# Neighbour masking and group tags moved from VectorE onto TensorE in the first graph layer, with finer buffer-release semaphores

A Trainium2 kernel in raw Bass, reviewed for correctness before it was run.

## The reference

~~~python
import numpy as np
import jax
import jax.numpy as jnp
def _softmax(x, axis=-1):
    return jax.nn.softmax(x, axis=axis)
def _gelu(x):
    return jax.nn.gelu(x, approximate=True)
def _silu(x):
    return jax.nn.silu(x)
def _sigmoid(x):
    return jax.nn.sigmoid(x)
def _layernorm(x, axis=-1, eps=1e-05):
    m = jnp.mean(x, axis=axis, keepdims=True)
    v = jnp.var(x, axis=axis, keepdims=True)
    return (x - m) / jnp.sqrt(v + eps)
def _scatter_add(tgt, idx, src, axis=0):
    return tgt.at[idx].add(src)
def _segment_sum(src, seg, n):
    return jax.ops.segment_sum(src, seg, n)
kernel_name = 'mk_adj_resnorm_d4_adj_r2_2a14a9'
def setup_inputs(seed: int=0):
    np.random.seed(seed)
    _w = jnp.asarray
    def _rec_inputs():
        import jax
        import jax.numpy as jnp
        _gk = jax.random.key(seed)
        x = -0.001547 + 1.001 * jax.random.normal(jax.random.fold_in(_gk, 1), (16, 512, 64), jnp.float32)
        _w = (1.0 + jnp.arange(512, dtype=jnp.float32)) ** (-0.5)
        _w = _w / _w.mean()
        _pij = jnp.clip(0.015625 * _w[:, None] * _w[None, :], 0.0, 1.0)
        _a = jax.random.uniform(jax.random.fold_in(_gk, 2), (16, 512, 512)) < _pij
        _a = jnp.logical_or(_a, jnp.swapaxes(_a, -1, -2))
        _af = _a.astype(jnp.float32)
        adj = _af
        _nm = jnp.ones((16, 512), dtype=bool)
        nodemask = _nm
        return (x, adj, nodemask)
    x, adj, nodemask = _rec_inputs()
    def _L0_gnn_setup():
        import jax, jax.numpy as jnp
        import numpy as np
        B, N, C, H = (8, 256, 64, 128)
        T, K = (10, 2)
        TAUS = (0.25, 0.5, 0.75)
        WTS = (0.25, 0.5, 0.25)
        EPS_GIN = 0.0
        AVG_DEG = 32.0
        key = jax.random.key(seed)
        ks = jax.random.split(key, 6)
        x = jax.random.normal(ks[0], (B, N, C), jnp.float32)
        u = jax.random.uniform(ks[1], (B, N, N))
        a = u < AVG_DEG / N
        adj = jnp.maximum(a, jnp.swapaxes(a, 1, 2)).astype(jnp.float32)
        mask = jax.random.bernoulli(ks[2], 0.9, (B, N))
        W1 = jax.random.normal(ks[3], (C, H), jnp.float32) / np.float32(np.sqrt(C))
        b1 = jnp.zeros((H,), jnp.float32)
        W2 = jax.random.normal(ks[4], (H, C), jnp.float32) / np.float32(np.sqrt(H))
        b2 = jnp.zeros((C,), jnp.float32)
        return {'x': x, 'adj': adj, 'mask': mask, 'W1': W1, 'b1': b1, 'W2': W2, 'b2': b2}
    _L0_gnn_all = _L0_gnn_setup()
    _L0_gnn_in = {k: v for k, v in _L0_gnn_all.items() if k in ('W1', 'b1', 'W2', 'b2')}
    del _L0_gnn_all
    def _L1_gnn_setup():
        import jax, jax.numpy as jnp
        import numpy as np
        B, N, F, U = (16, 1024, 64, 64)
        key = jax.random.key(seed)
        k1, k2, k3 = jax.random.split(key, 3)
        node_features = jax.random.normal(k1, (B, N, F), dtype=jnp.float32)
        adjacency_matrix = (jax.random.uniform(k2, (B, N, N)) < 0.01).astype(jnp.float32)
        kernel = jax.random.normal(k3, (F, U), dtype=jnp.float32) * (1.0 / np.sqrt(F))
        return {'node_features': node_features, 'adjacency_matrix': adjacency_matrix, 'kernel': kernel}
    _L1_gnn_all = _L1_gnn_setup()
    _L1_gnn_in = {k: v for k, v in _L1_gnn_all.items() if k in ('kernel',)}
    del _L1_gnn_all
    def _L2_gnn_setup():
        import jax, jax.numpy as jnp
        import numpy as np
        B, L, C, OUT = (32, 512, 64, 64)
        BN_EPS = 1e-05
        key = jax.random.key(seed)
        kH, kA, kW = jax.random.split(key, 3)
        H = jax.random.normal(kH, (B, L, C), dtype=jnp.float32)
        A = jax.random.uniform(kA, (B, L, L), dtype=jnp.float32)
        gamma = jnp.ones((C,), jnp.float32)
        beta = jnp.zeros((C,), jnp.float32)
        W = jax.random.normal(kW, (C, OUT), dtype=jnp.float32) * 0.05
        b = jnp.zeros((OUT,), jnp.float32)
        return {'H': H, 'A': A, 'gamma': gamma, 'beta': beta, 'W': W, 'b': b}
    _L2_gnn_all = _L2_gnn_setup()
    _L2_gnn_in = {k: v for k, v in _L2_gnn_all.items() if k in ('gamma', 'beta', 'W', 'b')}
    del _L2_gnn_all
    def _L3_gnn_setup():
        import jax, jax.numpy as jnp
        import numpy as np
        B, N, H = (4, 2048, 64)
        key = jax.random.key(seed)
        ks = jax.random.split(key, 12)
        s = 1.0 / np.sqrt(H)
        h = jax.random.normal(ks[0], (B, N, H), dtype=jnp.float32)
        A = jax.random.uniform(ks[1], (B, N, N), dtype=jnp.float32)
        W1 = jax.random.normal(ks[2], (H, H), dtype=jnp.float32) * s
        b1 = jnp.zeros((H,), dtype=jnp.float32)
        W2 = jax.random.normal(ks[3], (H, H), dtype=jnp.float32) * s
        b2 = jnp.zeros((H,), dtype=jnp.float32)
        W_ih = jax.random.normal(ks[4], (3 * H, H), dtype=jnp.float32) * s
        b_ih = jnp.zeros((3 * H,), dtype=jnp.float32)
        W_hh = jax.random.normal(ks[5], (3 * H, H), dtype=jnp.float32) * s
        b_hh = jnp.zeros((3 * H,), dtype=jnp.float32)
        return {'h': h, 'A': A, 'W1': W1, 'b1': b1, 'W2': W2, 'b2': b2, 'W_ih': W_ih, 'b_ih': b_ih, 'W_hh': W_hh, 'b_hh': b_hh}
    _L3_gnn_all = _L3_gnn_setup()
    _L3_gnn_in = {k: v for k, v in _L3_gnn_all.items() if k in ('W1', 'b1', 'W2', 'b2', 'W_ih', 'b_ih', 'W_hh', 'b_hh')}
    del _L3_gnn_all
    return {'x': x, 'adj': adj, 'nodemask': nodemask, 'L0_gnn_W1': _L0_gnn_in['W1'], 'L0_gnn_b1': _L0_gnn_in['b1'], 'L0_gnn_W2': _L0_gnn_in['W2'], 'L0_gnn_b2': _L0_gnn_in['b2'], 'L1_gnn_kernel': _L1_gnn_in['kernel'], 'L2_gnn_gamma': _L2_gnn_in['gamma'], 'L2_gnn_beta': _L2_gnn_in['beta'], 'L2_gnn_W': _L2_gnn_in['W'], 'L2_gnn_b': _L2_gnn_in['b'], 'L3_gnn_W1': _L3_gnn_in['W1'], 'L3_gnn_b1': _L3_gnn_in['b1'], 'L3_gnn_W2': _L3_gnn_in['W2'], 'L3_gnn_b2': _L3_gnn_in['b2'], 'L3_gnn_W_ih': _L3_gnn_in['W_ih'], 'L3_gnn_b_ih': _L3_gnn_in['b_ih'], 'L3_gnn_W_hh': _L3_gnn_in['W_hh'], 'L3_gnn_b_hh': _L3_gnn_in['b_hh']}
def reference(x, adj, nodemask, L0_gnn_W1, L0_gnn_b1, L0_gnn_W2, L0_gnn_b2, L1_gnn_kernel, L2_gnn_gamma, L2_gnn_beta, L2_gnn_W, L2_gnn_b, L3_gnn_W1, L3_gnn_b1, L3_gnn_W2, L3_gnn_b2, L3_gnn_W_ih, L3_gnn_b_ih, L3_gnn_W_hh, L3_gnn_b_hh):
    import jax
    import jax.numpy as jnp
    def _L0_gnn_ref(x, adj, mask, W1, b1, W2, b2):
        import jax, jax.numpy as jnp
        import numpy as np
        B, N, C, H = (8, 256, 64, 128)
        T, K = (10, 2)
        TAUS = (0.25, 0.5, 0.75)
        WTS = (0.25, 0.5, 0.25)
        EPS_GIN = 0.0
        AVG_DEG = 32.0
        Bc, Nc, Cc = x.shape
        eye = jnp.eye(Nc, dtype=bool)
        adj_ = jnp.where(eye, 1.0, adj)
        neigh = (adj_ > 0) & ~eye
        ni = neigh.astype(jnp.int32)
        rank = jnp.cumsum(ni, axis=-1) - ni
        nb = ni.sum(-1)
        skip = jnp.where(nb > T, (nb + K - 1) // K, 1)
        skip = jnp.maximum(skip, 1)
        sk = skip[:, :, None]
        rem = neigh & (sk > 1) & (rank % sk == sk - 1) & mask[:, :, None]
        rem = rem | jnp.swapaxes(rem, 1, 2)
        adj_d = jnp.where(rem, 0.0, adj_)
        nd = adj_d > 0
        vals = jnp.where(nd[..., None], x[:, None, :, :], jnp.inf)
        s = jnp.sort(vals, axis=2)
        nv = nd.sum(2)
        agg = jnp.zeros_like(x)
        for tau, w in zip(TAUS, WTS):
            pos = jnp.asarray(tau, x.dtype) * jnp.maximum(nv - 1, 0).astype(x.dtype)
            lo = jnp.floor(pos).astype(jnp.int32)
            hi = jnp.ceil(pos).astype(jnp.int32)
            frac = (pos - lo.astype(x.dtype))[..., None]
            idx_lo = jnp.broadcast_to(lo[:, :, None, None], (Bc, Nc, 1, Cc))
            idx_hi = jnp.broadcast_to(hi[:, :, None, None], (Bc, Nc, 1, Cc))
            v_lo = jnp.take_along_axis(s, idx_lo, axis=2)[:, :, 0, :]
            v_hi = jnp.take_along_axis(s, idx_hi, axis=2)[:, :, 0, :]
            agg = agg + jnp.asarray(w, x.dtype) * (v_lo + frac * (v_hi - v_lo))
        agg = jnp.where(nv[..., None] > 0, agg, 0.0)
        out = (1.0 + EPS_GIN) * x + agg
        h = jax.nn.relu(out @ W1 + b1)
        y = h @ W2 + b2
        return y * mask[..., None].astype(y.dtype)
    def _L1_gnn_ref(node_features, adjacency_matrix, kernel):
        import jax, jax.numpy as jnp
        import numpy as np
        B, N, F, U = (16, 1024, 64, 64)
        n = adjacency_matrix.shape[-1]
        adj = adjacency_matrix + jnp.eye(n, dtype=adjacency_matrix.dtype)
        row_sum = jnp.sum(adj, axis=-1)
        d_inv_sqrt = jnp.where(row_sum > 0, row_sum ** (-0.5), 0.0)
        norm_adj = d_inv_sqrt[:, :, None] * adj * d_inv_sqrt[:, None, :]
        transformed = jnp.einsum('bnf,fu->bnu', node_features, kernel)
        out = jnp.einsum('bnm,bmu->bnu', norm_adj, transformed)
        return jax.nn.relu(out)
    def _L2_gnn_ref(H, A, gamma, beta, W, b):
        import jax, jax.numpy as jnp
        import numpy as np
        B, L, C, OUT = (32, 512, 64, 64)
        BN_EPS = 1e-05
        batch, l, c = H.shape
        Hf = H.reshape(batch * l, c)
        mean = Hf.mean(axis=0)
        var = jnp.mean((Hf - mean) ** 2, axis=0)
        Hn = ((Hf - mean) * jax.lax.rsqrt(var + BN_EPS) * gamma + beta).reshape(batch, l, c)
        d = A.sum(axis=2)
        A_norm = jnp.sqrt(d)[:, :, None] * A * jax.lax.rsqrt(d)[:, None, :]
        A_hat = jnp.eye(l, dtype=A.dtype) - A_norm
        X = Hn @ W + b
        out = jnp.einsum('bij,bjo->bio', A_hat, X)
        return jax.nn.leaky_relu(out, negative_slope=0.01)
    def _L3_gnn_ref(h, A, W1, b1, W2, b2, W_ih, b_ih, W_hh, b_hh):
        import jax, jax.numpy as jnp
        import numpy as np
        B, N, H = (4, 2048, 64)
        m = jax.nn.relu(jnp.einsum('bnh,hk->bnk', h, W1) + b1)
        m = jax.nn.relu(jnp.einsum('bnh,hk->bnk', m, W2) + b2)
        msg = jax.nn.relu(jnp.einsum('bij,bjh->bih', A, m))
        gi = jnp.einsum('bnh,gh->bng', msg, W_ih) + b_ih
        gh = jnp.einsum('bnh,gh->bng', h, W_hh) + b_hh
        i_r, i_z, i_n = jnp.split(gi, 3, axis=-1)
        h_r, h_z, h_n = jnp.split(gh, 3, axis=-1)
        r = jax.nn.sigmoid(i_r + h_r)
        z = jax.nn.sigmoid(i_z + h_z)
        n = jnp.tanh(i_n + r * h_n)
        return (1.0 - z) * n + z * h
    x = _layernorm(x + _L0_gnn_ref(x, adj, nodemask, L0_gnn_W1, L0_gnn_b1, L0_gnn_W2, L0_gnn_b2), axis=-1)
    x = _layernorm(x + _L1_gnn_ref(x, adj, L1_gnn_kernel), axis=-1)
    x = _layernorm(x + _L2_gnn_ref(x, adj, L2_gnn_gamma, L2_gnn_beta, L2_gnn_W, L2_gnn_b), axis=-1)
    x = _layernorm(x + _L3_gnn_ref(x, adj, L3_gnn_W1, L3_gnn_b1, L3_gnn_W2, L3_gnn_b2, L3_gnn_W_ih, L3_gnn_b_ih, L3_gnn_W_hh, L3_gnn_b_hh), axis=-1)
    return x
_drawn_inputs = setup_inputs
def setup_inputs(seed=0):
    import zlib
    import numpy as np
    out = dict(_drawn_inputs(seed))
    spreads = {'L0_gnn_b1': (0.0, 0.1),
     'L0_gnn_b2': (0.0, 0.1),
     'L2_gnn_gamma': (1.0, 0.2),
     'L2_gnn_beta': (0.0, 0.1),
     'L2_gnn_b': (0.0, 0.1),
     'L3_gnn_b1': (0.0, 0.1),
     'L3_gnn_b2': (0.0, 0.1),
     'L3_gnn_b_ih': (0.0, 0.62),
     'L3_gnn_b_hh': (0.0, 0.745)}
    factors = {}
    for name, (base, spread) in spreads.items():
        noise = np.random.default_rng([zlib.crc32(name.encode()), seed]).standard_normal(out[name].shape)
        drawn = base * np.exp(spread * noise) if base else spread * noise
        out[name] = jnp.asarray(drawn.astype(out[name].dtype))
    for name, factor in factors.items():
        out[name] = (out[name] * factor).astype(out[name].dtype)
    return out
~~~

## The kernel before

This version passed the check below.

Parts that the change does not touch are left out, as marked.

~~~python
from contextlib import ExitStack
import concourse.bass as bass
from concourse import mybir
ALU = mybir.AluOpType
ACT = mybir.ActivationFunctionType
DT = mybir.dt
F32, F16, BF16, U16, I16, I32, U8 = DT.float32, DT.float16, DT.bfloat16, DT.uint16, DT.int16, DT.int32, DT.uint8
B, N, C, H = 16, 512, 64, 128
P = 128
NT = N // P
PAIRS = B // 2
G = 16
SPAN = N // G
WORD = 16
NH = N // WORD
K = 6
TRIM, KEEP = 10, 2
QW = (0.25, 0.5, 0.25)
EPS = 1e-5
SLOTS = 4
CW = 8
GROUPS = C // 8
STEEP = 64.0
TAUS = 3
FIRST, TAG = 0x7F80, 0x7C
DEEP = 6
HOT = 3
LEAD = (0, 4, 9, 14, 22)
SUM_AT = (4, 5, 6, 4)
LATE = LEAD[NT]
STEP = [LATE + n for n in (0, 1, 2, 4, 6, 7, 9, 11, 13, 14, 15, 17, 19, 21)]
UNITS = K * GROUPS
TURNS = K + K // 2
ORDER = (0, 4, 1, 5, 2, 6, 3, 7)
ROW_GROUP = (1, 1, 3, 3, 0, 0, 2, 2)
ROW_SLOT = (0, 1, 0, 1, 0, 1, 0, 1)
TURN_ORDER = (K, 0, K + 1, K + 2, 1, 2, 3, 4, 5)
FIELDS = (("sel_a", 256, F16), ("upper", 256, BF16), ("group_id", 512, F16), ("first_tag", 512, BF16),
          ("sum_to", 4 * 32, F32), ("one_u", 32, U16), ("ones_b", 1, BF16), ("sel_f", 64, BF16), ("eq_bias", 1, F32))
CONSTS = sum(n for _, n, _ in FIELDS)
def fields(t):
    at, views = 0, {}
    for name, n, dt in FIELDS:
        views[name] = t[:, at:at + n] if dt == F32 else t[:, at:at + n].bitcast(dt)
        at += n
    return views
def comparators(n):
# ... lines 48 to 64 left out
def staying(t, p, d):
    m = (d + p) // (2 * p)
    blocks = t.rearrange("q a (m t w) -> q a m t w", t=2, w=p)
    return blocks[:, :, 0:m, 0, :], blocks[:, :, N // (2 * p) - m:, 1, :]
def wait(eng, sem, value):
    if not isinstance(value, int) or value > 0:
        eng.wait_ge(sem, value)
# ... lines 72 to 89 left out
def build(nc, x_in, adj_in, mask_in, w0a, b0a, w0b, b0b, k1, gamma, beta, w2, b2,
          w3a, b3a, w3b, b3b, w_ih, b_ih, w_hh, b_hh, out):
    ctx = ExitStack()
    with ctx:
        def sb(name, shape, dt):
            return ctx.enter_context(nc.sbuf_tensor(name, shape, dt))
        def sem(name):
            return ctx.enter_context(nc.semaphore(name))
        parts_d = nc.dram_tensor("parts_d", [2, B, C, N], F16, kind="Internal").ap()
        adjt_d = nc.dram_tensor("adjt_d", [B, P, NT, N], BF16, kind="Internal").ap()
        xt_d = nc.dram_tensor("xt_d", [B, C, N], F32, kind="Internal").ap()
        consts_d = nc.dram_tensor("consts_d", [P, CONSTS], F32, kind="Internal").ap()
        x_all = sb("x_all", [P, NT, B, C], F32)
        ident = sb("ident", [P, P], F32)
        identb = sb("identb", [P, P], BF16)
        identh = sb("identh", [P, P], F16)
        minus = sb("minus", [P, P], BF16)
        rowsum = sb("rowsum", [P, B, NT], F32)
        mask_t = sb("mask_t", [P, NT, B], F32)
        stage_w = sb("stage_w", [P, 5, C], F32)
        ones_row = sb("ones_row", [1, P], F32)
        w0a_s = sb("w0a_s", [2 * C, H], F32)
        w0a_x = sb("w0a_x", [C, H], F32)
        b0a_s = sb("b0a_s", [H, 1], F32)
        w0b_s = sb("w0b_s", [H, C], F32)
        b0b_s = sb("b0b_s", [1, C], F32)
        k1_s = sb("k1_s", [C, C], F32)
# ... lines 117 to 128 left out
        with ExitStack() as bank_ctx:
            ring_pair = bank_ctx.enter_context(nc.psum_tensor("ring", [P, 2, 512], F32))
            bcast = bank_ctx.enter_context(nc.psum_tensor("bcast", [P, 3, 512], F32))
            rows = [bank_ctx.enter_context(nc.psum_tensor(f"rows{i}", [P, 512], F32)) for i in range(2)]
            found_bank = bank_ctx.enter_context(nc.psum_tensor("found_bank", [P, 512], F32))
# ... lines 134 to 137 left out
        bank = [ctx.enter_context(nc.psum_tensor(f"bank{i}", [P, 2, 512], F32)) for i in range(SLOTS)]
        sort_ctx = ExitStack()
        with sort_ctx:
            def ss(name, shape, dt):
                return sort_ctx.enter_context(nc.sbuf_tensor(name, shape, dt))
# ... lines 143 to 153 left out
            perm_2 = ss("perm_2", [P, PAIRS, 2, N // 2], F16)
            twos = sum(1 for step in steps if step[0] == 1)
            place = ss("place", [P, N], F32)
            mask_u = ss("mask_u", [B, N], U8)
            mask_f = ss("mask_f", [B, N], F32)
            stage = parts[:, :, :, :].rearrange("p s a n -> p (s a n)").bitcast(F32)
            made_of = fields(stage[:, 0:CONSTS])
            at_i = stage[:, 4096:4104].bitcast(I32)
            at_f = stage[:, 4104:4112]
            column, shift = delta[:, 0:512], swap[:, 0, 0:512]
            slot = swap[:, 1, :].bitcast(F32)[:, 0:4 * 32]
            column_f, fine_f, part_f = (delta[:, 512 + P * n:512 + P * n + P] for n in range(3))
            shrink = ss("shrink", [P, PAIRS], F32)
        outer = sb
        first_ctx = ExitStack()
        def sb(name, shape, dt):
            return first_ctx.enter_context(nc.sbuf_tensor(name, shape, dt))
        consts = sb("consts", [P, CONSTS], F32)
        views = fields(consts[:, :])
        upper, sel_a, sel_f, one_u, eq_bias = (views[n] for n in ("upper", "sel_a", "sel_f", "one_u", "eq_bias"))
        group_id, first_tag = (views[n].rearrange("p (g c) -> p g c", c=C) for n in ("group_id", "first_tag"))
        sum_to = views["sum_to"].rearrange("p (g c) -> p g c", c=32)
        ones_b = views["ones_b"][:, 0:1]
        below = sb("below", [P, TAUS, G * C], BF16)
        table = sb("table", [P, 2, 2 * GROUPS, C], F16)
        late = sb("late", [P, 4, G * C], U16)
        change, first = late[:, 0:3, :], late[:, 3, :].bitcast(BF16)
        adj_f = late[:, :, :].rearrange("p a n -> p (a n)").bitcast(F32).rearrange("p (t n) -> p t n", t=NT)
        first_at = sb("first_at", [P, G * C], BF16)
        adj_b = sb("adj_b", [P, NT, N], BF16)
        neigh_t = sb("neigh_t", [P, NT, N], BF16)
        apart_of = sb("apart_of", [P, 2, N], F16)
        drop1, kept_t = adj_b, neigh_t
        small = sb("small", [P, 16, NT], F32)
        small_u = sb("small_u", [P, 4, NT], U16)
        mult3 = sb("mult3", [P, NT, 3], U16)
        low3 = sb("low3", [P, NT, 3], U16)
        frac3 = sb("frac3", [P, NT, 3], U16)
# ... lines 192 to 247 left out
        bn_s = sb("bn_s", [C, 4], F32)
        w2f_s = sb("w2f_s", [C + 1, C], F32)
        root = sb("root", [P, B, NT], F32)
        inv_root = sb("inv_root", [P, B, NT], F32)
        last_mom = sb("last_mom", [P, 2, B, NT], F32)
        last_dev = sb("last_dev", [P, B, NT], F32)
        names = """x_loaded w_loaded const cdone xT_ps xT_ev step_done stay_done swap_ready swap_used parts_ready
            parts_out rank_ready rankT_ps rankT_ev mask_ready mT_ps adj_loaded adjb_ready adjT_ps adjT_ev adj_out
            first_picked size_picked sums_ps sums_ev perm_made twos_done stage_ready stage_out consts_in neighT_ready nb_ps middle_ready apart_ready cnt_ps drop_ready rs_ps kept_made kept_ready nv_ps nv_read member_ready cw_ps cw_ev
            tile_read cnt_read mask_used idx_ready idxT_ps idxT_ev table_in adjl_in bc_ps place_ps
            odd_in hot_ready row_ps prod_by_act prod_by_dve found_ps nb_read sum_ev xt_out span_ready unspan_clear unspan_in x_t_in x1T_ps x1T_ev gcn_ev h_ps h_ev y_ps z_ready
            sd_ready x1_ready tr_ps split_ready g_ps dve_chain out_done sp_passed pe_passed w23_ready wT_ps
            l1_done bT_ps bn_read bn_var bn_dev bn_shift b2f_ps w2f_ready roots2 cur_ready xt_ps xt_ev lin_ps
            cut_ready agg_ps var_ready dev_ready x3_ready ht_ps ht_ev m1_ps m1_ev m2_ps cut2_ready msg_ps msg_ev
            gate_ps rz_ready cand_ready new_ready graph_done last_var last_dev_ready tile_done""".split()
        S = {n: sem(n) for n in names}
        fine_in = [sem(f"fine_in{n}") for n in range(4)]
        adjs_in = [sem(f"adjs_in{q}") for q in range(SLOTS)]
        block = ctx.enter_context(nc.Block())
        flat = "p a b -> p (a b)"
# ... lines 268 to 275 left out
        def _(sp):
# ... lines 277 to 293 left out
            sp.wait_ge(S["stage_ready"], 1)
            sp.dma_start(consts_d, stage[:, 0:CONSTS]).then_inc(S["stage_out"], 16)
            sp.wait_ge(S["xT_ev"], PAIRS)
            for h in range(2):
                sp.dma_start(xt_d.rearrange("(a h) c n -> h c a n", h=2)[h], keys[0][C * h:C * h + C]).then_inc(S["xt_out"], 16)
            sp.wait_ge(S["span_ready"], 1)
            sp.wait_ge(S["unspan_clear"], 1)
            for h in range(2):
                for g8 in range(GROUPS):
                    for i in range(2):
                        to, at = sum_rows(g8) + 16 * i + 4 * (g8 % 4), C * h + 32 * i + 4 * g8
                        sp.dma_start(unspan[to:to + 4, :, h], span_of[at:at + 4, :]).then_inc(S["unspan_in"], 16)
            for s in range(2):
                sp.wait_ge(S["parts_ready"], s + 1)
# ... lines 308 to 335 left out
            def body(b, l, d):
                if d is not None:
                    if d:
                        hold(sp, S["h_ps"], d, S["sp_passed"])
                    sp.dma_start(x_t[:, :], xt_d[d]).then_inc(S["x_t_in"], 16)
                if l is not None:
                    if l:
                        hold(sp, S["row_ps"], l * UNITS, S["sp_passed"])
                    for q in range(4):
                        for s in range(2):
                            sp.dma_start(table[32 * q:32 * q + 32, s, :, 16 * q:16 * q + 16],
                                         parts_d[s, l].rearrange("(g q) (a e) -> q a g e", q=4, e=16)[q]).then_inc(S["table_in"], 16)
                    place_fine(l)
                if d is not None:
                    if d:
                        hold(sp, S["g_ps"], d * NT, S["sp_passed"])
                    hold(sp, S["adj_out"], 16 * d + 16, S["sp_passed"])
                    sp.dma_start(adj_l[:, :, :], adjt_d[d]).then_inc(S["adjl_in"], 16)
                if b is not None and b + 1 < B:
                    hold(sp, S["mask_used"], NT * b + NT, S["sp_passed"])
# ... lines 356 to 375 left out
        def _(g):
            n = [0]
            def made(ins):
                ins.then_inc(S["const"], 1)
                n[0] += 1
# ... lines 381 to 400 left out
            made(g.iota(column_f, [[1, 8], [0, 16]], base=0, channel_multiplier=0, allow_small_or_imprecise_dtypes=True))
            made(g.iota(fine_f, [[0, 8], [1, 16]], base=0, channel_multiplier=0, allow_small_or_imprecise_dtypes=True))
            here()
            g.drain().then_inc(S["cdone"], 1)
            made(g.memset(unspan[:, :, :, :], 0.0))
            here()
            g.drain().then_inc(S["unspan_clear"], 1)
            g.wait_ge(S["parts_out"], 64)
            made(g.memset(below[:, :, (G - 1) * C:], 1.0))
            made(g.memset(first_at[:, (G - 1) * C:], 0.0))
            made(g.memset(table[:, :, :, :], 0.0))
            here()
            g.drain().then_inc(S["cdone"], 1)
            g.wait_ge(S["rankT_ev"], PAIRS)
            g.wait_ge(S["swap_ready"], len(steps))
            made(g.memset(fine_rows[:, :, :], 1.0))
            here()
            g.drain().then_inc(S["cdone"], 1)
        @block.tensor
        def _(pe):
# ... lines 421 to 469 left out
                for i in range(NT):
                    for j in range(NT):
                        ins = mm(nb_sum[:, i:i + 1], neigh_t[:, j, P * i:P * i + P], ones_b[:, :], start=(j == 0), stop=(j == NT - 1))
                ins.then_inc(S["nb_ps"], 1)
            def count_up(b, i):
                if i == 1:
                    pe.wait_ge(S["nb_read"], b + 1)
                if i >= 2:
                    pe.wait_ge(S["apart_ready"], NT * b + i - 1)
                for j in range(NT):
                    ins = mm(ring[i % 2][:, P * j:N], neigh_t[:, j, P * i:P * i + P], upper[:, 0:N - P * j], start=(j == 0), stop=(j == NT - 1))
                ins.then_inc(S["cnt_ps"], 1)
            def both_ways(b, j):
                if j == 0:
                    pe.wait_ge(S["apart_ready"], NT * b + NT)
                    pe.wait_ge(S["drop_ready"], NT * b + NT)
                if j >= 2:
                    pe.wait_ge(S["kept_made"], NT * b + j - 1)
                mm(ring[j % 2][:, :], identb[:, :], neigh_t[:, j, :], start=True, stop=False)
                mm(ring[j % 2][:, :], minus[:, :], drop1[:, j, :], start=False, stop=False)
# ... lines 490 to 506 left out
            def spread(l, u):
# ... lines 508 to 510 left out
                if u >= behind:
                    pe.wait_ge(S["hot_ready"], UNITS * l + u - behind + 1)
                for h in range(2):
                    r = 32 * (2 * h + g8 // 4)
                    ins = mm(to[:, h, :], sel_a[r:r + 32, at:at + P], idx_t[r:r + 32, k, :], start=True, stop=True, tile_position=(r, 0))
                ins.then_inc(S["bc_ps"], 1)
            def away(l, u):
                k, g8 = unit(u)
# ... lines 519 to 522 left out
                if u == GROUPS:
                    pe.wait_ge(S["odd_in"], 256 * l + 256)
                if u >= 2:
                    wait_evicted(pe, S["prod_by_act"], S["prod_by_dve"], l, u - 2)
                r = 32 * ROW_GROUP[g8]
                mm(rows[u % 2][:, :], sel_f[r:r + 32, :], fine_rows[r:r + 32, 2 * k + ROW_SLOT[g8], :], start=True, stop=False,
                   tile_position=(r, 0), skip_group_check=True)
            def lookup(l, u):
                k, g8 = unit(u)
                if u == 0:
                    pe.wait_ge(S["table_in"], 128 * l + 128)
                pe.wait_ge(S["hot_ready"], UNITS * l + u + 1)
                for h in range(2):
                    for s in range(2):
                        ins = mm(rows[u % 2][C * h:C * h + C, :], table[:, s, GROUPS * h + g8, :], hot[:, u % HOT, h, :], start=False, stop=(s == 1),
                                 skip_group_check=True)
                ins.then_inc(S["row_ps"], 1)
            def total(l, m):
                if m == 0 and l:
                    pe.wait_ge(S["sum_ev"], l)
                wait_evicted(pe, S["prod_by_act"], S["prod_by_dve"], l, 4 * m + 3)
                for u in range(4 * m, 4 * m + 4):
                    g8 = unit(u)[1]
                    to = sum_rows(g8)
                    mm(found_bank[to:to + 32, :], sum_to[:, g8 % 4, :], prod[:, u % DEEP, :], start=(m == 0), stop=(u >= UNITS - 4),
                       skip_group_check=True).then_inc(S["found_ps"], 1)
            def dense_first(d):
                pe.wait_ge(S["sum_ev"], d + 1)
                if d:
                    pe.wait_ge(S["z_ready"], 3 * d)
                pe.wait_ge(S["sums_ev"], 2 * NT * min(d + 3, B))
                pe.wait_ge(S["x_t_in"], 16 * d + 16)
                mm(dense_bank[:, :], w0a_s[:, :], sum_t[:, :], start=True, stop=False)
                mm(dense_bank[:, :], w0a_x[:, :], x_t[:, :], start=False, stop=True).then_inc(S["h_ps"], 1)
            def dense_second(d):
                pe.wait_ge(S["h_ev"], d + 1)
                for i in range(NT):
                    mm(dense_bank[:, C * i:C * i + C], hid_t[:, P * i:P * i + P], w0b_s[:, :], start=True, stop=False)
                    ins = mm(dense_bank[:, C * i:C * i + C], ones_row[:, :], b0b_s[:, :], start=False, stop=True)
                ins.then_inc(S["y_ps"], 1)
            def dense_turn(d):
                hold(pe, S["x1_ready"], d + 1, S["pe_passed"])
                for i in range(NT):
                    ins = tp(dense_bank[0:C, P * i:P * i + P], pre[:, i, :], ident[:, :])
                ins.then_inc(S["x1T_ps"], 1)
            def dense_third(d):
                pe.wait_ge(S["x1T_ev"], d + 1)
                for i in range(NT):
                    ins = mm(dense_bank[:, C * i:C * i + C], feat_t[:, P * i:P * i + P], k1_s[:, :], start=True, stop=True)
                ins.then_inc(S["tr_ps"], 1)
            def dense_last(d):
                pe.wait_ge(S["split_ready"], d + 1)
                pe.wait_ge(S["adjl_in"], 16 * d + 16)
                for i in range(NT):
                    for s in range(3):
# ... lines 578 to 583 left out
            def turn_idx(b):
                pe.wait_ge(S["idx_ready"], b + 1)
                for u, k in enumerate(TURN_ORDER):
                    if u >= 2:
                        pe.wait_ge(S["idxT_ev"], TURNS * b + u - 1)
                    for i in range(NT):
                        if k < K:
                            ins = tp(rows[u % 2][:, :].bitcast(F16)[:, P * i:P * i + P], idx[:, i, k, :, :, :].rearrange("p b d e -> p (b d e)"), identh[:, :])
                        else:
                            ins = tp(rows[u % 2][:, :].bitcast(BF16)[:, P * i:P * i + P], idx_b[:, i, P * (k - K):P * (k - K) + P], identb[:, :])
                    ins.then_inc(S["idxT_ps"], 1)
                    if u == 3:
                        spread(b, 0)
                    if u == 6:
                        spread(b, 1)
            def sum_first(b, i):
                pe.wait_ge(S["first_picked"], NT * b + i + 1)
                wait(pe, S["sums_ev"], 2 * (NT * b + i))
                plane = picked[:, 3].bitcast(BF16)
                for g in range(G - 1):
                    ins = mm(first_sum.rearrange("p (k c) -> p k c", k=TAUS), identb[:, :], plane[:, :, C * g:C * g + C], start=(g == 0), stop=(g == G - 2),
                             skip_group_check=True)
                ins.then_inc(S["sums_ps"], 1)
            def sum_size(b, i):
                pe.wait_ge(S["size_picked"], NT * b + i + 1)
                plane, total_of = picked[:, 0].bitcast(F16), size_sum.rearrange("p (k c) -> p k c", k=TAUS)
                for g in range(G - 1):
                    ins = mm(total_of, identh[:, :], plane[:, :, C * g:C * g + C], start=(g == 0), stop=(g == G - 2), skip_group_check=True)
                ins.then_inc(S["sums_ps"], 1)
            def select(b, l):
# ... lines 614 to 803 left out
        def _(act):
# ... lines 805 to 807 left out
            for a in range(PAIRS):
                act.wait_ge(S["xT_ps"], a + 1)
                run(keys[0][:, a, :], ring[a % 2][:, :], ACT.Copy).then_inc(S["xT_ev"], 1)
            act.wait_ge(S["w_loaded"], 16 * 26)
            run(mask_f[:, :], mask_u[:, :], ACT.Copy).then_inc(S["mask_ready"], 1)
            act.wait_ge(S["mT_ps"], 1)
            run(mask_t[:, :, :].rearrange(flat), bcast[:, 0, 0:NT * B], ACT.Copy).then_inc(S["mask_ready"], 1)
            act.wait_ge(S["cdone"], 1)
            for a in range(PAIRS):
                run(perm_2[:, a], place[:, :].rearrange("q (k t) -> q t k", t=2), ACT.Copy).then_inc(S["perm_made"], 1)
            stays = 0
            for n, (p, r, d, m, at) in enumerate(steps):
                if r:
                    act.wait_ge(S["step_done"], n)
                    wait(act, S["stay_done"], stays)
                    for src, dst in zip(staying(keys[n % 2], p, d), staying(keys[1 - n % 2], p, d)):
                        ins = run(dst, src, ACT.Copy)
                    ins.then_inc(S["stay_done"], 1)
                    stays += 1
            def convert_one(b, i):
                run(adj_b[:, i, :], adj_f[:, i, :], ACT.Copy, accum_out=rowsum[:, b, i:i + 1]).then_inc(S["adjb_ready"], 1)
            def convert(b):
                act.wait_ge(S["adj_loaded"], 16 * b + 16)
# ... lines 831 to 833 left out
            def keep_one(b, j):
                act.wait_ge(S["adjT_ps"], NT * b + j + 1)
                run(neigh_t[:, j, :], ring[j % 2][:, :].bitcast(BF16)[:, 0:N], ACT.Copy).then_inc(S["adjT_ev"], 1)
            def keep_turned(b, lo, hi):
                if lo == 0:
# ... lines 839 to 841 left out
            def apart_from(b, i):
                if i == 0:
                    act.wait_ge(S["middle_ready"], b + 1)
                act.wait_ge(S["cnt_ps"], NT * b + i + 1)
                wait(act, S["drop_ready"], NT * b + i - 1)
                run(apart_of[:, i % 2, :], ring[i % 2][:, :], ACT.Abs, bias=s1[:, i:i + 1]).then_inc(S["apart_ready"], 1)
            def keep_left(b, j):
                act.wait_ge(S["rs_ps"], NT * b + j + 1)
                run(kept_t[:, j, :], ring[j % 2][:, :], ACT.Relu).then_inc(S["kept_made"], 1)
            def replay():
                act.wait_ge(S["step_done"], len(steps))
# ... lines 853 to 870 left out
                        keep_left(0, 2 * (e - 29))
                        keep_left(0, 2 * (e - 29) + 1)
                for a in range(PAIRS):
                    act.wait_ge(S["rankT_ps"], a + 1)
                    run(rank_t[:, :, 2 * a:2 * a + 2, :].rearrange("p t b c -> p t (b c)"),
                        ring[a % 2][:, :].bitcast(F16)[:, 0:N].rearrange("p (t q) -> p t q", t=NT), ACT.Copy).then_inc(S["rankT_ev"], 1)
            def chunk(b, i, n):
                u = CW * i + n
                if n == 0:
                    wait(act, S["tile_read"], NT * b + i - 1)
                    wait(act, S["cnt_read"], NT * b + i - 1)
                if n == 2:
                    wait(act, S["tile_read"], NT * b + i)
                act.wait_ge(S["cw_ps"], NT * CW * b + u + 1)
                at = slice(512 * (n % 2), 512 * (n % 2) + 512)
                dst = cnt2[:, i % 2, at] if n < 2 else words[:, n // 2, at] if n < 6 else first[:, at]
                run(dst, ring[u % 2][:, :], ACT.Copy).then_inc(S["cw_ev"], 1)
            def keep_sums(b, i):
                act.wait_ge(S["sums_ps"], 2 * (NT * b + i) + 2)
                run(result[:, 3, i, :, :].rearrange(flat).bitcast(BF16), first_sum, ACT.Copy).then_inc(S["sums_ev"], 1)
                run(result[:, 0, i, :, :].rearrange(flat), size_sum, ACT.Copy).then_inc(S["sums_ev"], 1)
            spread_to = [0]
            def units(l, n):
# ... lines 894 to 900 left out
            def evict(l, u):
                act.wait_ge(S["row_ps"], UNITS * l + u + 1)
                if u >= DEEP:
                    act.wait_ge(S["found_ps"], UNITS * l + u - DEEP + 1)
                run(prod[:, u % DEEP, :], rows[u % 2][:, :], ACT.Relu).then_inc(S["prod_by_act"], 1)
            def spread(l, u):
                act.wait_ge(S["bc_ps"], UNITS * l + u + 1)
                if u >= HOT:
                    act.wait_ge(S["row_ps"], UNITS * l + u - HOT + 1)
                run(hot[:, u % HOT].rearrange(flat), spread_bank(l, u)[0][:, 0:2, :].rearrange(flat), ACT.Relu, bias=eq_bias[:, :]).then_inc(S["hot_ready"], 1)
            def hidden(d):
                act.wait_ge(S["odd_in"], 256 * min(d + 2, B))
                act.wait_ge(S["h_ps"], d + 1)
                run(hid_t[:, :], dense_bank, ACT.Relu, bias=b0a_s[:, :]).then_inc(S["h_ev"], 1)
            def root_of(d, n):
                act.wait_ge(S["z_ready"], 3 * d + n + 1)
                run(inv[:, n % 2, :], small[:, 13 if n == 1 else 14, :], ACT.Sqrt).then_inc(S["sd_ready"], 1)
            def feature(d):
                act.wait_ge(S["x1T_ps"], d + 1)
                run(feat_t[:, :], dense_bank[0:C, :], ACT.Copy).then_inc(S["x1T_ev"], 1)
            def gcn_out(d):
                act.wait_ge(S["g_ps"], NT * d + NT)
                for i in range(NT):
                    ins = run(scaled[:, i, :], dense_bank[:, C * i:C * i + C], ACT.Relu, scale=inv[:, 1, i:i + 1])
                ins.then_inc(S["gcn_ev"], 1)
            def keep_sum(l, d):
                act.wait_ge(S["found_ps"], UNITS * l + UNITS)
                if l == 0:
                    act.wait_ge(S["unspan_in"], 16 * 4 * GROUPS)
                    act.wait_ge(S["cdone"], 3)
                if d is not None:
                    act.wait_ge(S["tr_ps"], d + 1)
                run(sum_t[:, :], found_bank[:, :], ACT.Identity, bias=unspan[:, 1, l % 2, l // 2:l // 2 + 1], scale=unspan[:, 0, l % 2, l // 2:l // 2 + 1]).then_inc(S["sum_ev"], 1)
            def select(b, l):
                if not b:
# ... lines 936 to 1086 left out
        def _(dve):
# ... lines 1088 to 1090 left out
            def did(ins):
                ins.then_inc(S["dve_chain"], 1)
                count[0] += 1
                return count[0]
            def need(n):
                if n > 0:
                    dve.wait_ge(S["dve_chain"], n)
# ... lines 1098 to 1117 left out
            did(v.tensor_copy(m31, at_i[:, 3:4]))
            need(count[0])
            did(ts(less_16, own_32, -16.0, None, ALU.add))
            did(ts(less_8, own_32, -8.0, None, ALU.add))
            did(ts(is_16, own_32, 16.0, None, ALU.is_equal))
            then(ts(m31, m31, -16.0, None, ALU.add))
            then(tt(m31, m31, m31, ALU.mult))
            did(ts(made_of["eq_bias"], m31, -0.5, None, ALU.mult))
            did(ts(minus[:, :], ident[:, :], -1.0, None, ALU.mult))
            did(ts(made_of["upper"], place[:, :], own_p, None, ALU.is_ge))
            did(ts(made_of["sum_to"], slot, of16, None, ALU.is_equal))
            did(ts(made_of["first_tag"], made_of["group_id"], 1.0 / 32, 1.0 + 2.0 / 32, ALU.mult, ALU.add))
            then(stt(out=shift, in0=column, scalar=own_32, in1=shift, op0=ALU.is_equal, op1=ALU.mult))
            then(stt(out=made_of["sel_a"], in0=column, scalar=less_16, in1=shift, op0=ALU.is_equal, op1=ALU.add))
            did(stt(out=part_f, in0=column_f, scalar=own_32, in1=fine_f, op0=ALU.is_equal, op1=ALU.mult))
            then(stt(out=fine_f, in0=fine_f, scalar=is_16, in1=fine_f, op0=ALU.mult, op1=ALU.mult))
            did(stt(out=part_f, in0=part_f, scalar=2.0, in1=fine_f, op0=ALU.mult, op1=ALU.subtract))
            then(ts(column_f, column_f, less_8, None, ALU.is_equal))
            then(tt(part_f, part_f, column_f, ALU.subtract))
            then(ts(made_of["sel_f"], part_f, 2.0 ** 15, None, ALU.mult))
            tell("stage_ready")
# ... lines 1139 to 1142 left out
            for n, (p, r, d, m, at) in enumerate(steps):
                lo, hi, _ = sides(keys[n % 2], p, r, d)
                new_lo, new_hi, _ = sides(keys[1 - n % 2], p, r, d)
                wait(dve, S["step_done"], n)
                wait(dve, S["stay_done"], stays)
                if n == 1:
                    dve.wait_ge(S["xt_out"], 32)
                tt(apart(swapped[:, at:at + PAIRS * m * p], m, p), lo, hi, ALU.is_gt)
                tt(new_lo, lo, hi, ALU.min)
# ... lines 1152 to 1220 left out
            def members(b, j):
# ... lines 1222 to 1232 left out
                tt(member[:, j, 1:4, :].rearrange("p s (g c) -> p s g c", g=G), own[:, :, :].unsqueeze(1).to_broadcast([P, 3, G, C]),
                   shares[:, :, j, :].unsqueeze(2).to_broadcast([P, 3, G, C]), ALU.mult).then_inc(S["member_ready"], 1)
            def clear_own(b):
                dve.wait_ge(S["adjT_ev"], NT * b + NT)
# ... lines 1237 to 1241 left out
            def middles(b):
                dve.wait_ge(S["nb_ps"], b + 1)
                did(ts(en, nb_sum, float(TRIM), None, ALU.is_gt))
                then(ts(small_u[:, 0, :], nb_sum, 1.0, None, ALU.add))
                tell("nb_read")
                did(tt(en, en, mask_t[:, :, b], ALU.mult))
                then(ts(small_u[:, 1, :], small_u[:, 0, :], 1, None, ALU.logical_shift_right))
                did(ts(f1, small_u[:, 1, :], 1.5, 1.0, ALU.mult, ALU.add))
                then(ts(f2, small_u[:, 1, :], 0.5, None, ALU.mult))
                did(tt(f1, f1, en, ALU.mult))
                then(tt(s2, f2, en, ALU.mult))
                then(ts(s1, f1, -1.0, 1.0, ALU.mult, ALU.add))
                tell("middle_ready")
            def drop(b, i):
                dve.wait_ge(S["apart_ready"], NT * b + i + 1)
                stt(out=drop1[:, i, :], in0=apart_of[:, i % 2, :], scalar=s2[:, i:i + 1], in1=adj_b[:, i, :], op0=ALU.is_equal, op1=ALU.mult).then_inc(S["drop_ready"], 1)
            def keep(b, j):
                dve.wait_ge(S["kept_made"], NT * b + j + 1)
                tt(kept_t[:, j, P * j:P * j + P], kept_t[:, j, P * j:P * j + P], identb[:, :], ALU.add).then_inc(S["kept_ready"], 1)
            def limits(b):
                dve.wait_ge(S["nv_ps"], b + 1)
                for t in range(3):
                    did(ts(mult3[:, :, t], nv_sum, float(t + 1), -float(t + 1), ALU.mult, ALU.add))
                tell("nv_read")
                did(ts(low3[:, :, :], mult3[:, :, :], 2, None, ALU.logical_shift_right))
# ... lines 1267 to 1275 left out
            def evict(l, u):
                dve.wait_ge(S["row_ps"], UNITS * l + u + 1)
                if u >= DEEP:
                    dve.wait_ge(S["found_ps"], UNITS * l + u - DEEP + 1)
                ts(prod[:, u % DEEP, :], rows[u % 2][:, :], 0.0, None, ALU.max).then_inc(S["prod_by_dve"], 1)
            evicted = [0]
            def units(l, n):
# ... lines 1283 to 1286 left out
            def select(b, i, l):
# ... lines 1288 to 1291 left out
                dve.wait_ge(S["cw_ev"], NT * CW * b + CW * i + 2)
                wait(dve, S["sums_ps"], 2 * (NT * b + i) - 1)
                need(count[0])
                for k in range(TAUS):
                    did(ts(starts[:, k, 0:last], cnt[:, 0:last], above[:, i, k:k + 1], None, ALU.is_equal))
                for k in range(TAUS):
                    did(ts(below[:, k, 0:last], cnt[:, 0:last], limit[:, i, k:k + 1], None, ALU.is_le))
                dve.wait_ge(S["cw_ev"], NT * CW * b + CW * i + 6)
                need(count[0])
                did(tt(change[:, 1:3, 0:last], words[:, 1:3, 0:last], words[:, 1:3, C:], ALU.bitwise_xor))
                did(v.tensor_copy(change[:, 1:3, last:], words[:, 1:3, 0:C]))
                dve.wait_ge(S["cw_ev"], NT * CW * b + CW * i + CW)
                then(ts(first[:, :].bitcast(U16), first[:, :].bitcast(U16), FIRST, None, ALU.bitwise_and))
                tt(first_at[:, 0:last], first[:, C:], first_tag[:, 1:, :].rearrange(flat), ALU.mult).then_inc(S["tile_read"], 1)
                dve.wait_ge(S["tile_read"], NT * b + i + 1)
                need(count[0])
                tt(starts[:, :, 0:last], starts[:, :, 0:last], first_at[:, 0:last].unsqueeze(1).to_broadcast([P, TAUS, last]), ALU.mult).then_inc(S["first_picked"], 1)
                then(ts(sizes, cnt[:, 0:last], 1024.0, None, ALU.add))
                did(tt(sizes[:, C:], sizes[:, C:], cnt[:, 0:last - C], ALU.subtract))
                need(count[0])
                v.engine_nop().then_inc(S["cnt_read"], 1)
                units(l, LEAD[i + 1])
                need(count[0])
                wait(dve, S["sums_ps"], 2 * (NT * b + i))
                tt(picked[:, 0].bitcast(F16)[:, :, 0:last], below[:, :, 0:last], sizes.unsqueeze(1).to_broadcast([P, TAUS, last]), ALU.mult).then_inc(S["size_picked"], 1)
                pick(1)
                tt(picked[:, 2], below[:, :, :], change[:, 2, :].unsqueeze(1).to_broadcast([P, TAUS, G * C]), ALU.mult).then_inc(S["mask_used"], 1)
                need(count[0])
                dve.wait_ge(S["mask_used"], NT * b + i + 1)
                a = picked[:, 1:3].rearrange("p w k n -> p (w k) n")
                n = G * C // 2
# ... lines 1323 to 1354 left out
            def bits_start(t_of):
                if t_of:
                    dve.wait_ge(S["idxT_ps"], TURNS * t_of)
                then(ts(t, cx, 1023, None, ALU.bitwise_and))
                lim = limit[:, :, :].rearrange("p i t -> p (i t)").unsqueeze(2).to_broadcast([P, NT * TAUS, C])
# ... lines 1360 to 1679 left out
_INS = ['x', 'adj', 'nodemask', 'L0_gnn_W1', 'L0_gnn_b1', 'L0_gnn_W2', 'L0_gnn_b2', 'L1_gnn_kernel', 'L2_gnn_gamma',
        'L2_gnn_beta', 'L2_gnn_W', 'L2_gnn_b', 'L3_gnn_W1', 'L3_gnn_b1', 'L3_gnn_W2', 'L3_gnn_b2', 'L3_gnn_W_ih',
        'L3_gnn_b_ih', 'L3_gnn_W_hh', 'L3_gnn_b_hh']
_OUTS = [((B, N, C), 'float32')]
def kernel(**inputs):
# ... lines 1685 to 1690 left out
    for name in _INS:
# ... lines 1692 to 1695 left out
        args.append(nc.dram_tensor(f"in_{name}_dram", a.shape, _mybir.dt.from_np(a.dtype), kind="ExternalInput").ap())
    for i, (shape, dtype) in enumerate(_OUTS):
        dt = _mybir.dt.from_np(_np.dtype(dtype))
        args.append(nc.dram_tensor(f"out_{i}_dram", shape, dt, kind="ExternalOutput").ap())
# ... lines 1700 to 1703 left out
~~~

## The change

The change takes elementwise work off VectorE in the first GNN layer. A `fence` matmul adds 4096 to every count that belongs to a real edge, and the bias `s1` takes it off again, so `drop` becomes a single compare with no multiply by the adjacency. The group tag of the first-member word moves into the stationary operand of `sum_first` as `tagged`, a scaled identity per group, which removes `first_at` and one VectorE multiply per tile. `tile_read` is split, so ScalarE may refill `words` after `words_read` and `first` after `first_picked`.

~~~diff
--- before.py
+++ after.py
@@ -22,8 +22,9 @@
 GROUPS = C // 8
 STEEP = 64.0
 TAUS = 3
 FIRST, TAG = 0x7F80, 0x7C
+FENCE = 4096.0
 DEEP = 6
 HOT = 3
 LEAD = (0, 4, 9, 14, 22)
 SUM_AT = (4, 5, 6, 4)
@@ -34,9 +35,9 @@
 ORDER = (0, 4, 1, 5, 2, 6, 3, 7)
 ROW_GROUP = (1, 1, 3, 3, 0, 0, 2, 2)
 ROW_SLOT = (0, 1, 0, 1, 0, 1, 0, 1)
 TURN_ORDER = (K, 0, K + 1, K + 2, 1, 2, 3, 4, 5)
-FIELDS = (("sel_a", 256, F16), ("upper", 256, BF16), ("group_id", 512, F16), ("first_tag", 512, BF16),
+FIELDS = (("sel_a", 256, F16), ("upper", 256, BF16), ("group_id", 512, F16), ("tagged", (G - 1) * 64, BF16),
           ("sum_to", 4 * 32, F32), ("one_u", 32, U16), ("ones_b", 1, BF16), ("sel_f", 64, BF16), ("eq_bias", 1, F32))
 CONSTS = sum(n for _, n, _ in FIELDS)
 def fields(t):
     at, views = 0, {}
@@ -103,8 +104,9 @@
         ident = sb("ident", [P, P], F32)
         identb = sb("identb", [P, P], BF16)
         identh = sb("identh", [P, P], F16)
         minus = sb("minus", [P, P], BF16)
+        fence = sb("fence", [P, P], BF16)
         rowsum = sb("rowsum", [P, B, NT], F32)
         mask_t = sb("mask_t", [P, NT, B], F32)
         stage_w = sb("stage_w", [P, 5, C], F32)
         ones_row = sb("ones_row", [1, P], F32)
@@ -159,8 +161,9 @@
             stage = parts[:, :, :, :].rearrange("p s a n -> p (s a n)").bitcast(F32)
             made_of = fields(stage[:, 0:CONSTS])
             at_i = stage[:, 4096:4104].bitcast(I32)
             at_f = stage[:, 4104:4112]
+            tags = stage[:, 4608:5120].bitcast(BF16)
             column, shift = delta[:, 0:512], swap[:, 0, 0:512]
             slot = swap[:, 1, :].bitcast(F32)[:, 0:4 * 32]
             column_f, fine_f, part_f = (delta[:, 512 + P * n:512 + P * n + P] for n in range(3))
             shrink = ss("shrink", [P, PAIRS], F32)
@@ -170,17 +173,16 @@
             return first_ctx.enter_context(nc.sbuf_tensor(name, shape, dt))
         consts = sb("consts", [P, CONSTS], F32)
         views = fields(consts[:, :])
         upper, sel_a, sel_f, one_u, eq_bias = (views[n] for n in ("upper", "sel_a", "sel_f", "one_u", "eq_bias"))
-        group_id, first_tag = (views[n].rearrange("p (g c) -> p g c", c=C) for n in ("group_id", "first_tag"))
+        group_id, tagged = (views[n].rearrange("p (g c) -> p g c", c=w) for n, w in (("group_id", C), ("tagged", P)))
         sum_to = views["sum_to"].rearrange("p (g c) -> p g c", c=32)
         ones_b = views["ones_b"][:, 0:1]
         below = sb("below", [P, TAUS, G * C], BF16)
         table = sb("table", [P, 2, 2 * GROUPS, C], F16)
         late = sb("late", [P, 4, G * C], U16)
         change, first = late[:, 0:3, :], late[:, 3, :].bitcast(BF16)
         adj_f = late[:, :, :].rearrange("p a n -> p (a n)").bitcast(F32).rearrange("p (t n) -> p t n", t=NT)
-        first_at = sb("first_at", [P, G * C], BF16)
         adj_b = sb("adj_b", [P, NT, N], BF16)
         neigh_t = sb("neigh_t", [P, NT, N], BF16)
         apart_of = sb("apart_of", [P, 2, N], F16)
         drop1, kept_t = adj_b, neigh_t
@@ -253,10 +255,10 @@
         last_dev = sb("last_dev", [P, B, NT], F32)
         names = """x_loaded w_loaded const cdone xT_ps xT_ev step_done stay_done swap_ready swap_used parts_ready
             parts_out rank_ready rankT_ps rankT_ev mask_ready mT_ps adj_loaded adjb_ready adjT_ps adjT_ev adj_out
             first_picked size_picked sums_ps sums_ev perm_made twos_done stage_ready stage_out consts_in neighT_ready nb_ps middle_ready apart_ready cnt_ps drop_ready rs_ps kept_made kept_ready nv_ps nv_read member_ready cw_ps cw_ev
-            tile_read cnt_read mask_used idx_ready idxT_ps idxT_ev table_in adjl_in bc_ps place_ps
-            odd_in hot_ready row_ps prod_by_act prod_by_dve found_ps nb_read sum_ev xt_out span_ready unspan_clear unspan_in x_t_in x1T_ps x1T_ev gcn_ev h_ps h_ev y_ps z_ready
+            cnt_read mask_used idx_ready idxT_ps idxT_ev table_in adjl_in bc_ps place_ps
+            odd_in words_read hot_ready row_ps prod_by_act prod_by_dve found_ps nb_read sum_ev xt_out span_ready unspan_clear unspan_in x_t_in x1T_ps x1T_ev gcn_ev h_ps h_ev y_ps z_ready
             sd_ready x1_ready tr_ps split_ready g_ps dve_chain out_done sp_passed pe_passed w23_ready wT_ps
             l1_done bT_ps bn_read bn_var bn_dev bn_shift b2f_ps w2f_ready roots2 cur_ready xt_ps xt_ev lin_ps
             cut_ready agg_ps var_ready dev_ready x3_ready ht_ps ht_ev m1_ps m1_ev m2_ps cut2_ready msg_ps msg_ev
             gate_ps rz_ready cand_ready new_ready graph_done last_var last_dev_ready tile_done""".split()
@@ -406,9 +408,8 @@
             here()
             g.drain().then_inc(S["unspan_clear"], 1)
             g.wait_ge(S["parts_out"], 64)
             made(g.memset(below[:, :, (G - 1) * C:], 1.0))
-            made(g.memset(first_at[:, (G - 1) * C:], 0.0))
             made(g.memset(table[:, :, :, :], 0.0))
             here()
             g.drain().then_inc(S["cdone"], 1)
             g.wait_ge(S["rankT_ev"], PAIRS)
@@ -475,10 +476,11 @@
                 if i == 1:
                     pe.wait_ge(S["nb_read"], b + 1)
                 if i >= 2:
                     pe.wait_ge(S["apart_ready"], NT * b + i - 1)
+                mm(ring[i % 2][:, :], fence[:, :], adj_b[:, i, :], start=True, stop=False)
                 for j in range(NT):
-                    ins = mm(ring[i % 2][:, P * j:N], neigh_t[:, j, P * i:P * i + P], upper[:, 0:N - P * j], start=(j == 0), stop=(j == NT - 1))
+                    ins = mm(ring[i % 2][:, P * j:N], neigh_t[:, j, P * i:P * i + P], upper[:, 0:N - P * j], start=False, stop=(j == NT - 1))
                 ins.then_inc(S["cnt_ps"], 1)
             def both_ways(b, j):
                 if j == 0:
                     pe.wait_ge(S["apart_ready"], NT * b + NT)
@@ -600,9 +602,9 @@
                 pe.wait_ge(S["first_picked"], NT * b + i + 1)
                 wait(pe, S["sums_ev"], 2 * (NT * b + i))
                 plane = picked[:, 3].bitcast(BF16)
                 for g in range(G - 1):
-                    ins = mm(first_sum.rearrange("p (k c) -> p k c", k=TAUS), identb[:, :], plane[:, :, C * g:C * g + C], start=(g == 0), stop=(g == G - 2),
+                    ins = mm(first_sum.rearrange("p (k c) -> p k c", k=TAUS), tagged[:, g, :], plane[:, :, C * g:C * g + C], start=(g == 0), stop=(g == G - 2),
                              skip_group_check=True)
                 ins.then_inc(S["sums_ps"], 1)
             def sum_size(b, i):
                 pe.wait_ge(S["size_picked"], NT * b + i + 1)
@@ -876,12 +878,13 @@
                         ring[a % 2][:, :].bitcast(F16)[:, 0:N].rearrange("p (t q) -> p t q", t=NT), ACT.Copy).then_inc(S["rankT_ev"], 1)
             def chunk(b, i, n):
                 u = CW * i + n
                 if n == 0:
-                    wait(act, S["tile_read"], NT * b + i - 1)
                     wait(act, S["cnt_read"], NT * b + i - 1)
                 if n == 2:
-                    wait(act, S["tile_read"], NT * b + i)
+                    wait(act, S["words_read"], NT * b + i)
+                if n == 6:
+                    wait(act, S["first_picked"], NT * b + i)
                 act.wait_ge(S["cw_ps"], NT * CW * b + u + 1)
                 at = slice(512 * (n % 2), 512 * (n % 2) + 512)
                 dst = cnt2[:, i % 2, at] if n < 2 else words[:, n // 2, at] if n < 6 else first[:, at]
                 run(dst, ring[u % 2][:, :], ACT.Copy).then_inc(S["cw_ev"], 1)
@@ -1123,11 +1126,14 @@
             then(ts(m31, m31, -16.0, None, ALU.add))
             then(tt(m31, m31, m31, ALU.mult))
             did(ts(made_of["eq_bias"], m31, -0.5, None, ALU.mult))
             did(ts(minus[:, :], ident[:, :], -1.0, None, ALU.mult))
+            did(ts(fence[:, :], ident[:, :], FENCE, None, ALU.mult))
             did(ts(made_of["upper"], place[:, :], own_p, None, ALU.is_ge))
             did(ts(made_of["sum_to"], slot, of16, None, ALU.is_equal))
-            did(ts(made_of["first_tag"], made_of["group_id"], 1.0 / 32, 1.0 + 2.0 / 32, ALU.mult, ALU.add))
+            then(ts(tags, made_of["group_id"], 1.0 / 32, 1.0 + 2.0 / 32, ALU.mult, ALU.add))
+            did(tt(made_of["tagged"].rearrange("p (g n) -> p g n", n=P), ident[:, :].unsqueeze(1).to_broadcast([P, G - 1, P]),
+                   tags.rearrange("p (g c) -> p g c", c=C)[:, 1:, 0:1].to_broadcast([P, G - 1, P]), ALU.mult))
             then(stt(out=shift, in0=column, scalar=own_32, in1=shift, op0=ALU.is_equal, op1=ALU.mult))
             then(stt(out=made_of["sel_a"], in0=column, scalar=less_16, in1=shift, op0=ALU.is_equal, op1=ALU.add))
             did(stt(out=part_f, in0=column_f, scalar=own_32, in1=fine_f, op0=ALU.is_equal, op1=ALU.mult))
             then(stt(out=fine_f, in0=fine_f, scalar=is_16, in1=fine_f, op0=ALU.mult, op1=ALU.mult))
@@ -1249,13 +1255,13 @@
                 did(ts(f1, small_u[:, 1, :], 1.5, 1.0, ALU.mult, ALU.add))
                 then(ts(f2, small_u[:, 1, :], 0.5, None, ALU.mult))
                 did(tt(f1, f1, en, ALU.mult))
                 then(tt(s2, f2, en, ALU.mult))
-                then(ts(s1, f1, -1.0, 1.0, ALU.mult, ALU.add))
+                then(ts(s1, f1, -1.0, 1.0 - FENCE, ALU.mult, ALU.add))
                 tell("middle_ready")
             def drop(b, i):
                 dve.wait_ge(S["apart_ready"], NT * b + i + 1)
-                stt(out=drop1[:, i, :], in0=apart_of[:, i % 2, :], scalar=s2[:, i:i + 1], in1=adj_b[:, i, :], op0=ALU.is_equal, op1=ALU.mult).then_inc(S["drop_ready"], 1)
+                ts(drop1[:, i, :], apart_of[:, i % 2, :], s2[:, i:i + 1], None, ALU.is_equal).then_inc(S["drop_ready"], 1)
             def keep(b, j):
                 dve.wait_ge(S["kept_made"], NT * b + j + 1)
                 tt(kept_t[:, j, P * j:P * j + P], kept_t[:, j, P * j:P * j + P], identb[:, :], ALU.add).then_inc(S["kept_ready"], 1)
             def limits(b):
@@ -1298,15 +1304,12 @@
                     did(ts(below[:, k, 0:last], cnt[:, 0:last], limit[:, i, k:k + 1], None, ALU.is_le))
                 dve.wait_ge(S["cw_ev"], NT * CW * b + CW * i + 6)
                 need(count[0])
                 did(tt(change[:, 1:3, 0:last], words[:, 1:3, 0:last], words[:, 1:3, C:], ALU.bitwise_xor))
-                did(v.tensor_copy(change[:, 1:3, last:], words[:, 1:3, 0:C]))
+                v.tensor_copy(change[:, 1:3, last:], words[:, 1:3, 0:C]).then_inc(S["words_read"], 1)
                 dve.wait_ge(S["cw_ev"], NT * CW * b + CW * i + CW)
                 then(ts(first[:, :].bitcast(U16), first[:, :].bitcast(U16), FIRST, None, ALU.bitwise_and))
-                tt(first_at[:, 0:last], first[:, C:], first_tag[:, 1:, :].rearrange(flat), ALU.mult).then_inc(S["tile_read"], 1)
-                dve.wait_ge(S["tile_read"], NT * b + i + 1)
-                need(count[0])
-                tt(starts[:, :, 0:last], starts[:, :, 0:last], first_at[:, 0:last].unsqueeze(1).to_broadcast([P, TAUS, last]), ALU.mult).then_inc(S["first_picked"], 1)
+                tt(starts[:, :, 0:last], starts[:, :, 0:last], first[:, C:].unsqueeze(1).to_broadcast([P, TAUS, last]), ALU.mult).then_inc(S["first_picked"], 1)
                 then(ts(sizes, cnt[:, 0:last], 1024.0, None, ALU.add))
                 did(tt(sizes[:, C:], sizes[:, C:], cnt[:, 0:last - C], ALU.subtract))
                 need(count[0])
                 v.engine_nop().then_inc(S["cnt_read"], 1)
~~~

## The check

The check is the build for the chip, then a run in the instruction-level simulator with its race detector on. The run must end, and the outputs must be finite and agree with the reference within bounds. The ways it can end:

A. it passes
B. a data race: two accesses to the same memory (SBUF, PSUM or DRAM) that nothing orders, a PSUM bank conflict among them
C. a semaphore race: a wait that different increments can meet, or an increment or clear that is not ordered with a wait and can change what the wait sees
D. deadlock or hang: instructions wait on each other for ever, whether the build finds the cycle, the simulator stops, or the run times out
E. NaN or inf turns up in an output or on the way
F. wrong values: finite, but they differ from the reference by more than the check allows
G. a read of memory that was never written or still holds another tile's data, or an access out of bounds
H. the build refuses the kernel: no space, an operand or instruction that the hardware rules do not allow, or a check of the builder such as low-precision accumulation
I. the chip stops the program with an error

## The review, before the run

**Fence arithmetic.**
- `fence` is 4096 on the diagonal, exact in bf16, and `adj_b` is 0 or 1. Row tile i of `adj_b` is the row tile that the count matmuls produce.
- On an edge the PSUM holds cnt + 4096 and `s1` is -1.5sk - 4096 when enabled. Abs gives |cnt - 1.5sk| as before: half-integers below 1024, exact in F16.
- Off an edge, cnt is at most 2sk, so the result is at least 4096 - 0.5sk, at least 3840. `s2` is at most 128, so they never match.
- When disabled, `s2` is 0. The value is cnt + 1 on an edge and about -4095 + cnt off it, so never zero.
- A self-loop on the diagonal behaves as before: neigh is 0 there, minus the drops, then Relu.

**PSUM group.** The fence matmul covers all of `ring[i % 2][:, :]` with `start=True`. The four count matmuls follow with `start=False` and the last has `stop`. It sits after the `nb_read` and `apart_ready` waits, so ring reuse is unchanged.

**`adj_b` aliases `drop1`.** PE now reads `adj_b[:, i, :]` in `count_up`, and DVE overwrites that slice in `drop`. The order is `cnt_ps`, then `apart_ready`, then the write. Other tiles touch other slices. `neigh_t` comes from transposing `adj_b`, so PE is already behind its conversion. `fence` is built beside `minus`, long before the DVE `clear_own` work that count_up depends on.

**`tagged`.**
- `then` emits the instruction and afterwards waits, so `tags` has landed before the broadcast multiply.
- `tagged[:, g]` carries tag g+1, matching `first[:, C:]` and the old `first_tag[:, 1:, :]`.
- Tags 1 + (g+2)/32 fit bf16, and `first` is a power of two after the 0x7F80 mask. The old bf16 products were exact, so the fp32 sums agree. Only G-1 = 15 groups are read, and 15·128 bf16 is 960 words.
- `made_of` now ends at word 2210, below `at_i` at 4096. `tags` at 4608:5120 needs `parts` to reach that far; its declaration is not shown.

**Semaphores.**
- `first_picked` and `words_read` each rise once per tile.
- ScalarE chunk 2 of tile t waits `words_read` >= t. The xor and the copy are the shown reads of `words`, and the copy is the later one on DVE.
- Chunk 6 waits `first_picked` >= t, the last shown read of `first`.
- Chunk 0 keeps `cnt_read`, which follows the old `tile_read` within a tile, so the dropped wait was redundant.
- The copy into `change[:, 1:3, last:]` no longer adds to `dve_chain`. The next `then` waits on a later DVE instruction, which covers it. The sort loop already relies on this: its `is_gt` and `min` have no increment of their own.
- Between `words_read` and `first_picked` of tile t-1, DVE waits only for chunks that ScalarE has already evicted, so no new cycle appears.
- The SP reload of `adj_f` over `late` still waits for `mask_used`, which follows every read of `first` and `change`.

**Space and overlay: the least trusted place.** `consts` grows by 1792 bytes, `first_at` frees 2048 and `fence` takes 256. The first phase nets to zero, while the sort phase and later phases need 256 more.

Relative to the sort buffers that share this memory, `below`, `table` and `late` move up 1792 bytes, and `adj_b` and everything after it move down 256. Graph 0 is processed during the sort replay, so a buffer that cleared a live sort buffer by less than its shift towards it would now race. Nothing shown sits on such an edge. A leftover use of `tile_read`, `first_at` or `first_tag` in hidden lines would stop the build; every shown use is replaced.

Chances: A 82%, B 6%, C 1%, D 2%, E 1%, F 3%, G 1%, H 4%, I 0%.

Forecast: A

## The result

The version passed the check. It also gave the right result on a Trainium2 chip.

## Why

The version passed the build, the simulator run with its race detector, and a run on the chip. No run with a part left out is shown, so the slips named below were not run.

**The fence numbers.** `small_u[:, 1, :]` is the skip sk, and `s1` becomes -1.5sk - 4096 when enabled. On an edge PSUM holds cnt + 4096, so `ACT.Abs` returns |cnt - 1.5sk|. It equals `s2` = 0.5sk exactly when cnt is sk or 2sk, as before. With 512 nodes sk is at most 256, so off an edge the result is at least 4096 - 0.5·256 = 3968, while `s2` is at most 128.

In the disabled case `s1` is -4095 and `s2` is 0. An edge gives cnt + 1 and a non-edge about 4095 - cnt, so neither is 0. The compare in `drop` therefore needs no multiply by `adj_b`. A non-edge meets 0.5sk when cnt is the fence plus sk, so, with cnt at most 511, a fence of 255 or less could let that happen at a large sk. Leaving 1.0 in place of `1.0 - FENCE` would move every edge off its target (not run).

**The accumulation group.** The new matmul carries `start=True` over all of `ring[i % 2]`, and the counts follow with `start=False`. If the j = 0 count had kept `start=(j == 0)`, it would have overwritten the fence. The matmul also stands after `pe.wait_ge(S["nb_read"], b + 1)` and the `apart_ready` wait. Placed above them, it could write a ring half that another engine was still reading (not run).

**`adj_b` and `drop1` are one buffer.** PE now reads `adj_b[:, i, :]` in `count_up`, and DVE overwrites the same slice in `drop`. The chain is `ins.then_inc(S["cnt_ps"], 1)`, then `apart_from` waiting for it and raising `apart_ready`, then `dve.wait_ge(S["apart_ready"], NT * b + i + 1)`. The write touches only slice i, so a fence matmul of another tile is not disturbed.

**The tags.** `tagged[:, g, :]` is the identity scaled by the tag of group g + 1, the group that `first[:, C:]` holds at position g. Its source is sliced with `[:, 1:, 0:1]`; slicing it with `[:, 0:G - 1, 0:1]` would have put every tag one group low (not run). The tags have five fraction bits, and the masked `first` holds only an exponent, so the products are exact in fp32, as they were in bf16. `then(ts(tags, ...))` waits before the broadcast multiply reads `tags`.

**The split of `tile_read`.** ScalarE chunk 2 of a tile overwrites `words`, and waits for the previous tile's `words_read`, raised by the copy that follows the xor on the same in-order engine. Chunk 6 overwrites `first`, and waits for `first_picked`, raised by the multiply that reads `first[:, C:]`. By itself, a wait for `words_read` at chunk 6 would not have covered that multiply (not run).

No cycle forms. In ScalarE's order, chunks 6 and 7 of the previous tile stand before chunk 2 of this tile. The chunks that DVE waits for before it raises `words_read` and `first_picked` for the previous tile are all among those earlier ones, and its other shown wait there, on `sums_ps`, is for a sum of the tile before that.

The copy into `change[:, 1:3, last:]` no longer counts in `dve_chain`. The later `then(ts(first[:, :]...` is counted and waited for, so the copy is finished before `change` is used.

**Space.** `consts` grows by 448 words, or 1792 bytes; `first_at` frees 2048; `fence` takes 256. The first-phase total is unchanged, but buffers shift against the sort buffers that share the memory. The pass shows that no shift made an unordered overlap in this run. How wide the margin is, the code as printed does not settle, nor how far `parts` reaches past `tags`.

## On a chip

The simulator need not reproduce the timing of same-engine hazards on silicon; the Trainium skill's VectorE page says a VectorE read right after a VectorE write can be stale without a semaphore or an intervening instruction. Here the `then` wait stands between the uncounted copy and the use of `change`, and the chip run gave the right result. That this holds under every timing on the chip rests on that page and the code, not on repeated runs, of which none is shown.

## The review in hindsight

The forecast was right. The deciding steps were the fence arithmetic on and off an edge, the chain `cnt_ps`, `apart_ready`, write for the aliased `adj_b`, and the match of chunk 2 to `words_read` and chunk 6 to `first_picked`. With the argument that no new cycle appears, they answered from shown lines the value, race and deadlock risks of the edited instructions; the memory overlay stayed open.

One number is looser than it need be. The review says the off-edge result is "at least 4096 - 0.5sk, at least 3840". With sk at most 256 the tight bound is 4096 - 128 = 3968. The looser one is still true, and either bound is far above the largest `s2` of 128.

Its least trusted place, the shifted overlay with the sort buffers, turned out harmless. The review could weigh that only by size and by the buffers whose shapes are printed.

## What to carry to other kernels

When a mask is folded into an accumulation as a large offset, work out both the masked and unmasked ranges at the largest values the data allow, the disabled case included, and check that the offset is exact in its dtype and removed in full. Check too that only the first matmul of the group starts it: the Trainium skill's PSUM page says a second start clears the written bits of its bank and quadrants and overwrites the partial sum at its own outputs instead of adding to it. When one release semaphore is split, list every reader of each buffer, and, where the readers are compute instructions, make the refill wait for an increment on the last of them, or on a later compute instruction, on each engine that reads it.
